# A change to a kernel

A Trainium2 kernel in raw Bass. Each change is traced through the code before it is run; then its result is given, and at the end why.

## The inputs

From the reference program:

~~~python
kernel_name = 'mk_gnn_preln_d1_gnn_r64_351d08'
_drawn_inputs = setup_inputs
def setup_inputs(seed: int=0):
    np.random.seed(seed)
    _w = jnp.asarray
    def _rec_inputs():
        import jax
        import jax.numpy as jnp
        _gk = jax.random.key(seed)
        x = -0.0001006 + 1 * jax.random.normal(jax.random.fold_in(_gk, 1), (100000, 96), jnp.float32)
        src = jax.random.randint(jax.random.fold_in(_gk, 2), (25000,), 0, 100000, jnp.int32)
        dst = jax.random.randint(jax.random.fold_in(_gk, 3), (25000,), 0, 100000, jnp.int32)
        _o = jnp.argsort(dst, stable=True)
        src = src[_o]
        dst = dst[_o]
        edge_attr_64 = 0.000189758 + 1.00013 * jax.random.normal(jax.random.fold_in(_gk, 11), (25000, 64), jnp.float32)
        return (x, src, dst, edge_attr_64)
    x, src, dst, edge_attr_64 = _rec_inputs()
    def _L0_gnn_setup():
        import jax, jax.numpy as jnp
        import numpy as np
        N, E = (50000, 12500)
        NODE_DIM, EDGE_DIM = (96, 64)
        IN_DIM = 2 * NODE_DIM + EDGE_DIM
        key = jax.random.key(seed)
        k = jax.random.split(key, 7)
        h = jax.random.normal(k[0], (N, NODE_DIM), dtype=jnp.float32)
        edge_index = jax.random.randint(k[1], (2, E), 0, N, dtype=jnp.int64)
        edge_attr = jax.random.normal(k[2], (E, EDGE_DIM), dtype=jnp.float32)
        s = 1.0 / np.sqrt(IN_DIM)
        W_e = jax.random.uniform(k[3], (IN_DIM, NODE_DIM), jnp.float32, -s, s)
        b_e = jax.random.uniform(k[4], (NODE_DIM,), jnp.float32, -s, s)
        W_n = jax.random.uniform(k[5], (IN_DIM, NODE_DIM), jnp.float32, -s, s)
        b_n = jax.random.uniform(k[6], (NODE_DIM,), jnp.float32, -s, s)
        return {'h': h, 'edge_index': edge_index, 'edge_attr': edge_attr, 'W_e': W_e, 'b_e': b_e, 'W_n': W_n, 'b_n': b_n}
    _L0_gnn_all = _L0_gnn_setup()
    _L0_gnn_in = {k: v for k, v in _L0_gnn_all.items() if k in ('W_e', 'b_e', 'W_n', 'b_n')}
    del _L0_gnn_all
    return {'x': x, 'src': src, 'dst': dst, 'edge_attr_64': edge_attr_64, 'L0_gnn_W_e': _L0_gnn_in['W_e'], 'L0_gnn_b_e': _L0_gnn_in['b_e'], 'L0_gnn_W_n': _L0_gnn_in['W_n'], 'L0_gnn_b_n': _L0_gnn_in['b_n']}
def setup_inputs(seed=0):
    import zlib
    import numpy as np
    out = dict(_drawn_inputs(seed))
    spreads = {}
    factors = {'L0_gnn_b_e': 28.764, 'L0_gnn_b_n': 21.866}
    for name, (base, spread) in spreads.items():
        noise = np.random.default_rng([zlib.crc32(name.encode()), seed]).standard_normal(out[name].shape)
        drawn = base * np.exp(spread * noise) if base else spread * noise
        out[name] = jnp.asarray(drawn.astype(out[name].dtype))
    for name, factor in factors.items():
        out[name] = (out[name] * factor).astype(out[name].dtype)
    return out
~~~

## The kernel

This version passes the check below. Parts that the changes do not touch are left out, as marked.

~~~python
import concourse.bass as bass
from concourse import mybir
from contextlib import ExitStack
FP32 = mybir.dt.float32
I32 = mybir.dt.int32
ALU = mybir.AluOpType
ACT = mybir.ActivationFunctionType
AX = mybir.AxisListType
P = 128
NODES, D = 100000, 96
EDGES, DE = 25000, 64
IN = 2 * D + DE
TILES = -(-EDGES // P)
TB = 4
STEPS = TILES // TB
LAST_EDGES = EDGES - (TILES - 1) * P
R = 16
CHUNK = P * R
ROWS = 2 * TB + R
NS = 4
OUTER = (STEPS - 1) // NS
BY_DVE = 2
PAD = float(1 << 20)
AHEAD = 2
EPS = 1e-5
SLACK = AHEAD * CHUNK - (TB - 1) * (CHUNK // TB)
assert STEPS * TB == TILES and OUTER * NS + 1 == STEPS and STEPS * CHUNK >= NODES > (STEPS - 1) * CHUNK
def build(nc, x, src, dst, edge_attr, w_e, b_e, w_n, b_n, out, count_table):
    ctx = ExitStack()
    with ctx:
        def sb(name, shape, dt=FP32):
            return ctx.enter_context(nc.sbuf_tensor(name, shape, dt))
        def pb(name, shape):
            return ctx.enter_context(nc.psum_tensor(name, shape, FP32))
        def sem(name):
            return ctx.enter_context(nc.semaphore(name))
        def sems(name):
            return [sem(f"{name}{u}") for u in range(NS)]
        ident = sb("ident", [P, P])
        ones = sb("ones", [P, P])
# ... lines 41 to 61 left out
        scatter_idx = [sb(f"scatter_idx{u}", [P, TB], I32) for u in range(NS)]
        node_x = [sb(f"node_x{u}", [P, R, D]) for u in range(NS)]
        node_out = [sb(f"node_out{u}", [P, R, D]) for u in range(NS)]
        edge_x = [sb(f"edge_x{u}", [P, TB, 2, D]) for u in range(NS)]
        concat = [sb(f"concat{u}", [P, TB, IN]) for u in range(NS)]
# ... lines 67 to 69 left out
        rstd = [sb(f"rstd{u}", [P, ROWS]) for u in range(NS)]
# ... lines 71 to 130 left out
        node_stored = sems("node_stored")
        scattered = sems("scattered")
        gather_idx_ready = sem("gather_idx_ready")
        stats_done = sem("stats_done")
        parts_done = sem("parts_done")
        diff_sq_done = sem("diff_sq_done")
        var_done = sem("var_done")
        log_var_done = sem("log_var_done")
        rough_done = sem("rough_done")
        newton1_done = sem("newton1_done")
        newton2_done = sem("newton2_done")
        rstd_done = sem("rstd_done")
        shift_done = sem("shift_done")
        edge_norm_done = sem("edge_norm_done")
        dve_norm_done = sem("dve_norm_done")
        node_norm_done = sem("node_norm_done")
        base_done = sem("base_done")
        node_sum_done = sem("node_sum_done")
        trans_done = [sem(f"trans_done{h}") for h in range(2)]
        trans_out = [sem(f"trans_out{h}") for h in range(2)]
# ... lines 151 to 169 left out
        r_later_done = sem("r_later_done")
        r_sum_done = sem("r_sum_done")
        r_mask_done = sem("r_mask_done")
        r_idx_done = sem("r_idx_done")
        r_gathered = sem("r_gathered")
        r_clamped = sem("r_clamped")
        r_inv_done = sem("r_inv_done")
        r_new_done = sem("r_new_done")
        block = ctx.enter_context(nc.Block())
        def steps(eng, step, tail, peeled=2):
            for i in range(NS * peeled):
                step(i, i // NS, i % NS)
            with eng.Fori(peeled, OUTER) as o:
                for u in range(NS):
                    step(o * NS + u, o, u)
            for i in range(STEPS - 1, STEPS + tail):
                step(i, i // NS, i % NS)
        def back(i, o, u, n):
            return i - n, o - (1 if n % NS > u else 0) - n // NS, (u - n) % NS
        def runs_step(i):
            return not isinstance(i, int) or 0 <= i < STEPS
        def runs_rows(i):
            return not isinstance(i, int) or -1 <= i < STEPS
        def ends(i, passed):
            return isinstance(i, int) and i >= STEPS + passed and i - 2 < STEPS
        def wait(eng, semaphore, value):
            if not isinstance(value, int) or value > 0:
                eng.wait_ge(semaphore, value)
        def chunk_of(t, i):
            if isinstance(i, int):
                first = min(i * CHUNK, NODES - CHUNK)
                return t[first:first + CHUNK, :].rearrange("(p r) d -> p r d", p=P)
            v = t[0:(STEPS - 1) * CHUNK, :].rearrange("(c p r) d -> c p r d", p=P, r=R)
            return v[bass.ds(i, 1), :, :, :].rearrange("a p r d -> (a p) r d")
        def load_index_rows(eng, n, t, shift_by, loaded):
            half = P * P
            full = (TILES - 1) * P
            k = LAST_EDGES - shift_by
            eng.dma_start(index_rows[:, n, 0, :], t[shift_by:shift_by + half].rearrange("(t e) -> t e", e=P)).then_inc(loaded, 16)
            eng.wait_ge(padding_done, 1)
            eng.dma_start(index_rows[0:TILES - 1 - P, n, 1, :],
                          t[half + shift_by:full + shift_by].rearrange("(t e) -> t e", e=P)).then_inc(loaded, 16)
            eng.dma_start(index_rows[TILES - 1 - P:TILES - P, n, 1, 0:k],
                          t[full + shift_by:EDGES].rearrange("(a e) -> a e", a=1)).then_inc(loaded, 16)
        @block.sync
        def _(sp):
            load_index_rows(sp, 0, dst, 0, dst_rows_loaded)
            def step(i, o, u):
                n, on, un = back(i, o, u, 1)
                tail = (STEPS - 1) * TB * P
                if runs_step(n):
                    wait(sp, trans_done[1], n - NS + 1)
                    if isinstance(n, int) and n == STEPS - 1:
                        m = (TB - 1) * P
                        sp.dma_start(concat[un][:, 0:TB - 1, 2 * D:IN],
                                     edge_attr[tail:tail + m, :].rearrange("(t p) f -> p t f", p=P)).then_inc(edge_loaded[un], 16)
                        sp.dma_start(concat[un][0:LAST_EDGES, TB - 1, 2 * D:IN],
                                     edge_attr[tail + m:EDGES, :]).then_inc(edge_loaded[un], 16)
                    else:
                        ev = edge_attr[0:tail, :].rearrange("(b t p) f -> b p t f", t=TB, p=P)
                        e_src = ev[n, :, :, :] if isinstance(n, int) else ev[bass.ds(n, 1), :, :, :].rearrange("a p t f -> (a p) t f")
                        sp.dma_start(concat[un][:, :, 2 * D:IN], e_src).then_inc(edge_loaded[un], 16)
                j, oj, uj = back(i, o, u, NS)
                if runs_step(j):
                    wait(sp, node_sum_done, j + 1)
                    if isinstance(j, int) and j == STEPS - 1:
                        sp.wait_ge(node_stored[(j - 1) % NS], 16 * ((j - 1) // NS + 1))
                    sp.dma_start(chunk_of(out, j), node_out[uj][:, :, :]).then_inc(node_stored[uj], 16)
                if runs_step(i):
                    sp.dma_start(node_x[u][:, :, :], chunk_of(x, i)).then_inc(node_loaded[u], 16)
                if isinstance(i, int) and i == 0:
                    load_index_rows(sp, 2, dst, 1, next_rows_loaded)
                k, ok, uk = back(i, o, u, 2)
                if runs_step(k):
                    wait(sp, same_done, k - NS + 1)
                    across = dst_across[uk][:, :, :].rearrange("p t e -> p (t e)")
                    dv = dst[0:tail].rearrange("(b e) -> b e", e=TB * P)
                    if isinstance(k, int) and k == STEPS - 1:
                        d_src, across = dst[tail:EDGES], across[:, 0:EDGES - tail]
                    else:
                        d_src = dv[k, :] if isinstance(k, int) else dv[bass.ds(k, 1), :].rearrange("a e -> (a e)")
                    sp.dma_start(across, d_src.partition_broadcast(P)).then_inc(across_loaded[uk], 16)
            steps(sp, step, NS)
            for u in range(NS):
                sp.wait_ge(node_stored[u], 16 * ((STEPS - 1 - u) // NS + 1))
        @block.gpsimd
        def _(pool):
# ... lines 257 to 264 left out
            nc.gpsimd.affine_select(out=later[:, :], in_=ones[:, :], compare_op=ALU.is_gt, fill=0.0, base=0,
                                    pattern=[[-1, P]], channel_multiplier=1).then_inc(const_done, 1)
            def step(i, o, u):
                if runs_step(i):
                    wait(pool, gather_idx_ready, i + 1)
                    wait(pool, base_done, i - NS + 1)
                    pool.sem_inc(pool_go, 1)
                    for t in range(TB):
                        for side in range(2):
                            nc.gpsimd.indirect_dma_start(
                                out=edge_x[u][:, t, side, :], out_offset=None, in_=x,
                                in_offset=bass.IndirectOffsetOnAxis(ap=gather_idx[u][:, t, side:side + 1], axis=0),
                            ).then_inc(gathered[u], 16)
                lag = NS + 2
                j, oj, uj = back(i, o, u, lag)
                if runs_step(j):
                    wait(pool, final_done, j + 1)
                    for n in range(AHEAD + 1 if isinstance(j, int) and j == 0 else 1):
                        c, oc, uc = back(i, o, u, lag - AHEAD + n)
                        if runs_step(c):
                            pool.wait_ge(node_stored[uc], oc * 16 + 16)
                    pool.sem_inc(pool_go, 1)
                    for t in range(TB):
                        nc.gpsimd.indirect_dma_start(
                            out=out, in_=final[uj][:, t, :], in_offset=None,
                            out_offset=bass.IndirectOffsetOnAxis(ap=scatter_idx[uj][:, t:t + 1], axis=0),
                            bounds_check=NODES - 1, oob_is_err=False).then_inc(scattered[uj], 16)
            steps(pool, step, NS + 2)
            for u in range(NS):
                pool.wait_ge(scattered[u], 16 * TB * ((STEPS - 1 - u) // NS + 1))
            pool.wait_ge(flag_done, 1)
            bad = pool.value_load(flag[0:1, 0:1], min_val=0, max_val=1)
            with pool.If(bad != 0):
                pool.wait_ge(r_zeroed, 1)
                pool.dma_start(count_table.rearrange("(p n) a -> p (n a)", p=80), zeros).then_inc(r_written, 16)
                with pool.Fori(0, TILES) as t:
# ... lines 301 to 310 left out
                    pool.wait_ge(r_written, t * 16 + 32)
                with pool.Fori(0, TILES) as t:
                    pool.wait_ge(r_idx_done, t + TILES + 1)
                    pool.sem_inc(pool_go, 1)
# ... lines 315 to 327 left out
        def _(act):
            load_index_rows(act, 1, src, 0, src_rows_loaded)
            for n, w in enumerate((w_e, w_n)):
                act.dma_start(weights[:, :, n * D:(n + 1) * D], w.rearrange("(b p) d -> p b d", p=P)).then_inc(weights_loaded, 16)
            for n, b in enumerate((b_e, b_n)):
                act.dma_start(bias[:, n * D:(n + 1) * D], b.rearrange("(a d) -> a d", a=1)).then_inc(weights_loaded, 16)
            nc.scalar.preload_act_table_set("natural_log_exp_and_others")
            def norm_nodes(u, us, lo, hi):
                for r in range(lo, hi):
                    c = 2 * TB + r
                    last = nc.scalar.activation(node_out[u][:, r, :], node_x[u][:, r, :], ACT.Relu,
                                                bias=shift[us][:, c:c + 1], scale=rstd[us][:, c:c + 1])
                return last
            def sigmoid(n):
                wait(act, log_gate_done, n + 1)
                wait(act, message_done, n)
                nc.scalar.activation(gate[:, :, :], log_gate[:, :, :], ACT.Exp).then_inc(gate_done, 1)
            def step(i, o, u):
                k, ok, uk = back(i, o, u, 1)
                j, oj, uj = back(i, o, u, 2)
                m, om, um = back(i, o, u, 3)
                if runs_step(m) and not ends(i, 1):
                    sigmoid(m)
                if runs_rows(k):
                    wait(act, shift_done, k + 2)
                if runs_step(k):
                    wait(act, trans_done[1], k - NS + 1)
                    wait(act, base_done, k - NS + 1)
                    for t in range(TB):
                        for side in range(2):
                            c = 2 * t + side
                            last = nc.scalar.activation(concat[uk][:, t, side * D:(side + 1) * D], edge_x[uk][:, t, side, :],
                                                        ACT.Relu, bias=shift[uk][:, c:c + 1], scale=rstd[uk][:, c:c + 1])
                    last.then_inc(edge_norm_done, 1)
                if runs_step(i):
                    wait(act, node_stored[u], o * 16)
                    norm_nodes(u, uk, 0, 4)
                if runs_step(k):
                    for h in range(2):
                        wait(act, trans_done[h], k + 1)
                        wait(act, z_done, k)
                        nc.scalar.activation(concat_t[:, h, :, :, :], trans_ps[h][:, :, :, :], ACT.Copy).then_inc(trans_out[h], 1)
                if runs_step(j):
                    wait(act, z_done, j + 1)
                    wait(act, log1p_done, j)
                    nc.scalar.activation(magnitude[:, :, :], z_ps[uj % 2][:, :, 0:2 * D], ACT.Abs).then_inc(magnitude_done, 1)
                if runs_step(i):
                    norm_nodes(u, uk, 4, 5)
                if runs_step(j):
                    wait(act, magnitude_done, j + 1)
                    nc.scalar.activation(magnitude[:, :, :], magnitude[:, :, :], ACT.Exp, scale=-1.0).then_inc(decay_done, 1)
                if runs_step(i):
                    norm_nodes(u, uk, 5, 6)
                if runs_step(j):
                    wait(act, decay_done, j + 1)
                    wait(act, softplus_done, j)
                    nc.scalar.activation(log1p[:, :, :], magnitude[:, :, :], ACT.Ln, bias=1.0).then_inc(log1p_done, 1)
                if runs_step(i):
                    norm_nodes(u, uk, 6, R - BY_DVE - 3)
                if runs_rows(i):
                    wait(act, var_done, i + 2)
                    nc.scalar.activation(log_var[:, :], var96[:, :], ACT.Ln, scale=1.0 / D).then_inc(log_var_done, 1)
                if runs_step(i):
                    norm_nodes(u, uk, R - BY_DVE - 3, R - BY_DVE - 2)
                if runs_rows(i):
                    wait(act, log_var_done, i + 2)
                    nc.scalar.activation(rough[:, :], log_var[:, :], ACT.Exp, scale=-0.5).then_inc(rough_done, 1)
                if runs_step(i):
                    norm_nodes(u, uk, R - BY_DVE - 2, R - BY_DVE).then_inc(node_norm_done, 1)
                if ends(i, 0):
                    sigmoid(j)
            step(-1, -1, NS - 1)
            steps(act, step, 2)
        @block.vector
        def _(dve):
            nc.vector.memset(index_rows[:, 0:3:2, 1, :], int(PAD))
            nc.vector.memset(index_rows[:, 1, 1, :], 0).then_inc(padding_done, 1)
            nc.vector.memset(dst_col[:, 0:1], -1.0).then_inc(padding_done, 1)
            nc.vector.memset(gather_f[:, TILES:, :], 0.0).then_inc(padding_done, 1)
            nc.vector.memset(stats[:, 0:2 * TB, :], 1.0).then_inc(padding_done, 1)
            nc.vector.memset(messages[:, :, D:D + 1], 1.0).then_inc(message_ones_done, 1)
# ... lines 409 to 418 left out
            dve.wait_ge(gather_f_done, 2)
            def gather_columns(i, u):
                cols4 = bass.ds(i * TB, TB) if not isinstance(i, int) else slice(i * TB, (i + 1) * TB)
                nc.vector.tensor_copy(gather_idx[u][:, :, :], gather_f[:, cols4, :]).then_inc(gather_idx_ready, 1)
            for u in range(NS):
                gather_columns(u, u)
            def direct_way():
                links = [0]
                def link(ins):
                    links[0] += 1
                    ins.then_inc(check_done, 1)
                    dve.wait_ge(check_done, links[0])
                dve.wait_ge(next_rows_loaded, 48)
                nc.vector.tensor_copy(index_rows_f[:, 2, :, :], index_rows[:, 2, :, :]).then_inc(rows_f_done, 1)
                nc.vector.tensor_copy(dst_col[:, 1:1 + TILES], cols_ps[0][:, 0:TILES]).then_inc(cols_read, 1)
                dve.wait_ge(const_done, 6)
                dve.wait_ge(rows_f_done, 3)
                link(nc.vector.tensor_copy(limit[:, :], limit_i[:, :]))
                dst_r, next_r = index_rows_f[:, 0, :, :], index_rows_f[:, 2, :, :]
                nc.vector.tensor_tensor(broken[:, :, :], dst_r, next_r, ALU.is_gt)
                link(nc.vector.tensor_scalar(real[:, :, :], dst_r, PAD, None, ALU.is_lt))
                for b in range(2):
                    nc.vector.scalar_tensor_tensor(out=ahead[:, b, :], in0=dst_r[:, b, :], scalar=limit[:, b:b + 1],
                                                   in1=real[:, b, :], op0=ALU.is_ge, op1=ALU.mult)
                link(nc.vector.tensor_tensor(runs[:, :], dst_r[:, :, 0], dst_r[:, :, P - 1], ALU.is_equal))
                link(nc.vector.tensor_tensor(broken[:, :, :], broken[:, :, :], ahead[:, :, :], ALU.add))
                link(nc.vector.tensor_tensor(runs[:, :], runs[:, :], real[:, :, 0], ALU.mult))
                nc.vector.tensor_reduce(broken_sum[:, :], broken[:, :, :], AX.XY, ALU.add)
                link(nc.vector.tensor_reduce(runs_sum[:, :], runs[:, :], AX.X, ALU.add))
                nc.vector.tensor_tensor(violations[:, :], broken_sum[:, :], runs_sum[:, :], ALU.add).then_inc(violations_done, 1)
                dve.wait_ge(cols_read, 1)
                dve.wait_ge(cols_done, 3)
                nc.vector.tensor_tensor(next_col[:, :], dst_col[:, 1:1 + TILES], cols_ps[2][:, 0:TILES],
                                        ALU.is_equal).then_inc(cols_read, 1)
                dve.wait_ge(violations_summed, 1)
                link(nc.vector.tensor_scalar(skip[:, :], r_ps[:, 0:1], 0.5, None, ALU.is_gt))
                nc.vector.tensor_copy(flag[:, :], skip[:, :]).then_inc(flag_done, 1)
                dve.wait_ge(cols_read, 2)
                link(nc.vector.tensor_scalar(next_col[:, :], next_col[:, :], skip[:, 0:1], PAD, ALU.max, ALU.mult))
                link(nc.vector.tensor_tensor(scatter_f[:, :], next_col[:, :], dst_col[:, 1:1 + TILES], ALU.add))
            def tiles_of(i, first=0):
                if isinstance(i, int):
                    return slice(i * TB + first, i * TB + first + TB)
                return bass.ds(i * TB + first, TB)
            def node_stats(u, lo, hi):
                for r in range(lo, hi):
                    last = nc.vector.bn_stats(stats[:, 2 * TB + r, :], node_x[u][:, r, :])
                return last
            def counts(m, om, um):
                wait(dve, sum_done, m + 1)
                nc.vector.tensor_scalar(count[:, :], sum_ps[:, :, D], 1.0, None, ALU.max).then_inc(count_done, 1)
                wait(dve, scattered[um], om * (16 * TB))
                nc.vector.tensor_copy(scatter_idx[um][:, :], scatter_f[:, tiles_of(m)])
            def inverse_counts(m):
                wait(dve, count_done, m + 1)
                nc.vector.reciprocal(inv_count[:, :], count[:, :]).then_inc(inv_done, 1)
            def rows_to_write(m, um, lo, hi):
                wait(dve, inv_done, m + 1)
                for t in range(lo, hi):
                    last = nc.vector.scalar_tensor_tensor(out=final[um][:, t, :], in0=sum_ps[:, t, 0:D],
                                                          scalar=inv_count[:, t:t + 1], in1=base[um % 2][:, t, :],
                                                          op0=ALU.mult, op1=ALU.add)
                if hi == TB:
                    last.then_inc(final_done, 1)
            def message(n):
                wait(dve, gate_done, n + 1)
                wait(dve, softplus_done, n + 1)
                nc.vector.tensor_tensor(messages[:, tiles_of(n), 0:D], gate[:, :, :], softplus[:, :, :],
                                        ALU.mult).then_inc(message_done, 1)
            def equality(n, on, un):
                wait(dve, across_loaded[un], on * 16 + 16)
                wait(dve, sum_done, n)
                for prev in range(2):
                    col = dst_col[:, tiles_of(n, 1 - prev)].unsqueeze(2).to_broadcast([P, TB, P])
                    last = nc.vector.tensor_tensor(same[:, prev, :, :], dst_across[un][:, :, :], col, ALU.is_equal)
                last.then_inc(same_done, 1)
            def step(i, o, u):
                k, ok, uk = back(i, o, u, 1)
                j, oj, uj = back(i, o, u, 2)
                m, om, um = back(i, o, u, 3)
                c, oc, uc = back(i, o, u, -1)
                now = runs_step(c)
                edge_turn = runs_step(m) and not ends(i, 1)
                if now:
                    dve.wait_ge(node_loaded[uc], oc * 16 + 16)
                if runs_rows(k):
                    wait(dve, rough_done, k + 2)
                    nc.vector.tensor_tensor(rough_sq[:, :], rough[:, :], rough[:, :], ALU.mult).then_inc(newton1_done, 1)
                    if now:
                        node_stats(uc, 0, 1)
                    wait(dve, newton1_done, k + 2)
                    nc.vector.scalar_tensor_tensor(out=correction[:, :], in0=rough_sq[:, :], scalar=-0.5 / D, in1=var96[:, :],
                                                   op0=ALU.mult, op1=ALU.mult).then_inc(newton2_done, 1)
                    if now:
                        node_stats(uc, 1, 2)
                    wait(dve, newton2_done, k + 2)
                    wait(dve, node_norm_done, k - NS + 2)
                    nc.vector.scalar_tensor_tensor(out=rstd[uk][:, :], in0=correction[:, :], scalar=1.5, in1=rough[:, :],
                                                   op0=ALU.add, op1=ALU.mult).then_inc(rstd_done, 1)
                    if now:
                        node_stats(uc, 2, 3)
                    wait(dve, rstd_done, k + 2)
                    nc.vector.scalar_tensor_tensor(out=shift[uk][:, :], in0=mean2[uk][:, :], scalar=-0.5, in1=rstd[uk][:, :],
                                                   op0=ALU.mult, op1=ALU.mult).then_inc(shift_done, 1)
                elif now:
                    node_stats(uc, 0, 3)
                if runs_step(j):
                    wait(dve, final_done, j - 1)
                    wait(dve, edge_norm_done, j + 1)
                    nc.vector.tensor_tensor(base[uj % 2][:, :, :], edge_x[uj][:, :, 1, :], concat[uj][:, :, D:2 * D],
                                            ALU.add).then_inc(base_done, 1)
                if runs_step(k):
                    wait(dve, node_norm_done, k + 1)
                    wait(dve, dve_norm_done, k + 1)
                    nc.vector.scalar_tensor_tensor(out=node_out[uk][:, :, :], in0=node_out[uk][:, :, :], scalar=0.0,
                                                   in1=node_x[uk][:, :, :], op0=ALU.max, op1=ALU.add).then_inc(node_sum_done, 1)
                if runs_step(i):
                    wait(dve, shift_done, k + 2)
                    wait(dve, node_stored[u], o * 16)
                    for r in range(R - BY_DVE, R):
                        s = 2 * TB + r
                        last = nc.vector.tensor_scalar(node_out[u][:, r, :], node_x[u][:, r, :], rstd[uk][:, s:s + 1],
                                                       shift[uk][:, s:s + 1], ALU.mult, ALU.add)
                    last.then_inc(dve_norm_done, 1)
                if edge_turn:
                    equality(m, om, um)
                    message(m)
                if now:
                    last = node_stats(uc, 3, R)
                if runs_step(i):
                    dve.wait_ge(gathered[u], o * (16 * 2 * TB) + 16 * 2 * TB)
                    for r in range(2 * TB):
                        last = nc.vector.bn_stats(stats[:, r, :], edge_x[u][:, r // 2, r % 2, :])
                if runs_rows(i):
                    last.then_inc(stats_done, 1)
                n = i + NS
                if runs_step(i) and (not isinstance(n, int) or n < STEPS):
                    gather_columns(n, u)
                if edge_turn:
                    counts(m, om, um)
                if runs_rows(i):
                    wait(dve, stats_done, i + 2)
                    nc.vector.tensor_tensor(half_diff[:, :], stats[:, :, 1], stats[:, :, 4], ALU.subtract).then_inc(parts_done, 1)
                    nc.vector.scalar_tensor_tensor(out=sq_sum[:, :], in0=stats[:, :, 2], scalar=D * EPS, in1=stats[:, :, 5],
                                                   op0=ALU.add, op1=ALU.add).then_inc(parts_done, 1)
                    nc.vector.tensor_tensor(mean2[u][:, :], stats[:, :, 1], stats[:, :, 4], ALU.add).then_inc(parts_done, 1)
                if edge_turn:
                    inverse_counts(m)
                if runs_rows(i):
                    wait(dve, parts_done, i * 3 + 6)
                    nc.vector.tensor_tensor(diff_sq[:, :], half_diff[:, :], half_diff[:, :], ALU.mult).then_inc(diff_sq_done, 1)
                if edge_turn:
                    rows_to_write(m, um, 0, 2)
                if runs_rows(i):
                    wait(dve, diff_sq_done, i + 2)
                    nc.vector.scalar_tensor_tensor(out=var96[:, :], in0=diff_sq[:, :], scalar=D / 4.0, in1=sq_sum[:, :],
                                                   op0=ALU.mult, op1=ALU.add).then_inc(var_done, 1)
                if edge_turn:
                    rows_to_write(m, um, 2, TB)
                if runs_step(j):
                    wait(dve, log1p_done, j + 1)
                    wait(dve, gate_done, j)
                    nc.vector.scalar_tensor_tensor(out=log_gate[:, :, :], in0=z_ps[uj % 2][:, :, 0:D], scalar=0.0,
                                                   in1=log1p[:, :, 0:D], op0=ALU.min, op1=ALU.subtract
                                                   ).then_inc(log_gate_done, 1)
                if runs_step(j):
                    wait(dve, message_done, j)
                    nc.vector.scalar_tensor_tensor(out=softplus[:, :, :], in0=z_ps[uj % 2][:, :, D:2 * D], scalar=0.0,
                                                   in1=log1p[:, :, D:2 * D], op0=ALU.max, op1=ALU.add
                                                   ).then_inc(softplus_done, 1)
                if ends(i, 0):
                    equality(j, oj, uj)
                    message(j)
                    counts(j, oj, uj)
                    inverse_counts(j)
                    rows_to_write(j, uj, 0, TB)
            step(-1, -1, NS - 1)
            direct_way()
            steps(dve, step, 2)
            bad = dve.value_load(flag[0:1, 0:1], min_val=0, max_val=1)
            def tile_indices(t, n):
                dst_t = dst_col[:, bass.ds(t + 1, 1)]
                dve.wait_ge(r_written, n * 16 + 16)
                nc.vector.tensor_scalar(diag, ident[:, :], dst_t, None, ALU.mult).then_inc(r_diag_done, 1)
                dve.wait_ge(r_across_done, n + 1)
                nc.vector.tensor_scalar(r_same, r_ps[:, P:2 * P], dst_t, None, ALU.is_equal).then_inc(r_same_done, 1)
                dve.wait_ge(r_same_done, n + 1)
                nc.vector.tensor_tensor(r_later, r_same, later[:, :], ALU.mult).then_inc(r_later_done, 1)
                dve.wait_ge(r_sum_done, n + 1)
                nc.vector.tensor_scalar(r_mask[:, :], r_ps[:, D + 1:D + 2], 0.5, PAD, ALU.is_gt, ALU.mult).then_inc(r_mask_done, 1)
                nc.vector.tensor_scalar(r_gather_f[:, :], dst_t, float(NODES - 1), None, ALU.min).then_inc(r_mask_done, 1)
                dve.wait_ge(r_mask_done, n * 2 + 2)
                nc.vector.tensor_copy(r_gather[:, :], r_gather_f[:, :])
                nc.vector.tensor_tensor(r_scatter[:, :], r_mask[:, :], dst_t, ALU.add).then_inc(r_idx_done, 1)
            with dve.If(bad != 0):
                nc.vector.memset(zeros, 0.0).then_inc(r_zeroed, 1)
                with dve.Fori(0, TILES) as t:
                    tile_indices(t, t)
                    dve.wait_ge(r_gathered, t * 16 + 16)
                    nc.vector.tensor_tensor(r_count_new[:, :], r_count[:, :], r_ps[:, D:D + 1], ALU.add).then_inc(r_new_done, 1)
                with dve.Fori(0, TILES) as t:
                    tile_indices(t, t + TILES)
                    dve.wait_ge(r_gathered, t * 32 + 16 * TILES + 32)
                    nc.vector.tensor_scalar(r_count_new[:, :], r_count[:, :], 1.0, None, ALU.max).then_inc(r_clamped, 1)
                    dve.wait_ge(r_clamped, t + 1)
                    nc.vector.reciprocal(r_inv[:, :], r_count_new[:, :]).then_inc(r_inv_done, 1)
                    dve.wait_ge(r_inv_done, t + 1)
                    nc.vector.scalar_tensor_tensor(out=r_row_new[:, :], in0=r_ps[:, 0:D], scalar=r_inv[:, 0:1], in1=r_row[:, :],
                                                   op0=ALU.mult, op1=ALU.add).then_inc(r_new_done, 1)
        @block.tensor
        def _(pe):
# ... lines 630 to 640 left out
            def sums(j):
# ... lines 642 to 644 left out
                for t in range(TB):
# ... lines 646 to 651 left out
                    last = nc.tensor.matmul(sum_ps[:, t, :], same[:, 1, t, :], prev, start=False, stop=True)
                last.then_inc(sum_done, 1)
            def step(i, o, u):
                k, ok, uk = back(i, o, u, 1)
                if runs_step(k):
                    wait(pe, edge_norm_done, k + 1)
                    pe.wait_ge(edge_loaded[uk], ok * 16 + (32 if isinstance(k, int) and k == STEPS - 1 else 16))
                    for h in range(2):
                        wait(pe, trans_out[h], k)
                        for t in range(2):
                            for b in range(2):
                                last = nc.tensor.transpose(trans_ps[h][:, t, b, :], concat[uk][:, 2 * h + t, b * P:(b + 1) * P],
                                                           ident[:, :])
                        last.then_inc(trans_done[h], 1)
                m = i - 3
                if runs_step(m) and not ends(i, 1):
                    sums(m)
                if runs_step(k):
                    wait(pe, softplus_done, k - 1)
                    for h in range(2):
                        wait(pe, trans_out[h], k + 1)
                        for t in range(2):
                            z = z_ps[uk % 2][:, 2 * h + t, 0:2 * D]
                            nc.tensor.matmul(z, ones[0:1, :], bias[0:1, :], start=True, stop=False)
                            for b in range(2):
                                last = nc.tensor.matmul(z, concat_t[:, h, t, b, :], weights[:, b, :], start=False, stop=(b == 1))
                    last.then_inc(z_done, 1)
                if ends(i, 0):
                    sums(i - 2)
# ... lines 681 to 683 left out
            def tile_sums(t, n):
                pe.wait_ge(r_diag_done, n + 1)
                nc.tensor.matmul(r_ps[:, P:2 * P], ones[:, :], diag, start=True, stop=True).then_inc(r_across_done, 1)
                pe.wait_ge(r_later_done, n + 1)
                m = messages[:, bass.ds(t, 1), :].rearrange("p a c -> p (a c)")
                nc.tensor.matmul(r_ps[:, 0:D + 1], r_same, m, start=True, stop=True)
                nc.tensor.matmul(r_ps[:, D + 1:D + 2], r_later, ones[:, 0:1], start=True, stop=True).then_inc(r_sum_done, 1)
# ... lines 691 to 695 left out
_INS = ["x", "src", "dst", "edge_attr_64", "L0_gnn_W_e", "L0_gnn_b_e", "L0_gnn_W_n", "L0_gnn_b_n"]
def kernel(**inputs):
# ... lines 698 to 703 left out
    for name in _INS:
        a = _np.ascontiguousarray(inputs[name])
        arrays[f"in_{name}"] = a
        args.append(nc.dram_tensor(f"in_{name}", a.shape, _mybir.dt.from_np(a.dtype), kind="ExternalInput").ap())
    out = nc.dram_tensor("out", (NODES, D), FP32, kind="ExternalOutput").ap()
    count_table = nc.dram_tensor("count_table", (NODES, 1), FP32, kind="Internal").ap()
# ... lines 710 to 712 left out
~~~

## The check

Each version is built for the chip and then run in the instruction-level simulator with its race detector on. The run must end, and the outputs must be finite and agree with the reference within bounds. A version can fail by a data race, a semaphore race, a deadlock, NaN or inf, wrong values, a read of memory that it has not written, or a refusal by the build. The simulator fills memory that was never written with NaN and refuses most reads of bytes that still belong to an earlier tile. The race detector takes semaphore waits and drains, with what follows from them, as order. Queue order serves between TensorE's matmuls and transposes, except in the row-tile case below; on another engine it does not order a compute instruction's write after an earlier compute instruction's read, whatever the distance. It also counts as data races, when nothing orders them, two engines on one PSUM bank and 32-partition quadrant, reads included; two matmuls from different row tiles of one tiling mode into one bank and quadrant; and two Pool instructions in which different Q7 cores both read or both write the same 16 partitions, the cores being counted from each operand's start partition. A wait on an engine's compute instruction covers its earlier compute instructions. Most reads of SBUF or PSUM bytes last written under another tensor's name are refused, padding included.

## Change 1, to the kernel above

~~~diff
--- before.py
+++ after.py
@@ -21,6 +21,7 @@
 OUTER = (STEPS - 1) // NS
 BY_DVE = 2
 PAD = float(1 << 20)
+LEAD = 2
 AHEAD = 2
 EPS = 1e-5
 SLACK = AHEAD * CHUNK - (TB - 1) * (CHUNK // TB)
@@ -176,20 +177,23 @@
         r_inv_done = sem("r_inv_done")
         r_new_done = sem("r_new_done")
         block = ctx.enter_context(nc.Block())
-        def steps(eng, step, tail, peeled=2):
+        def steps(eng, step, tail, peeled=2, until=OUTER):
             for i in range(NS * peeled):
                 step(i, i // NS, i % NS)
-            with eng.Fori(peeled, OUTER) as o:
+            with eng.Fori(peeled, until) as o:
                 for u in range(NS):
                     step(o * NS + u, o, u)
-            for i in range(STEPS - 1, STEPS + tail):
+            for i in range(until * NS, STEPS + tail):
                 step(i, i // NS, i % NS)
         def back(i, o, u, n):
             return i - n, o - (1 if n % NS > u else 0) - n // NS, (u - n) % NS
         def runs_step(i):
             return not isinstance(i, int) or 0 <= i < STEPS
         def runs_rows(i):
-            return not isinstance(i, int) or -1 <= i < STEPS
+            return not isinstance(i, int) or -LEAD <= i < STEPS
+        def first_steps(step):
+            for i in range(-LEAD, 0):
+                step(i, i // NS, i % NS)
         def ends(i, passed):
             return isinstance(i, int) and i >= STEPS + passed and i - 2 < STEPS
         def wait(eng, semaphore, value):
@@ -215,7 +219,7 @@
         def _(sp):
             load_index_rows(sp, 0, dst, 0, dst_rows_loaded)
             def step(i, o, u):
-                n, on, un = back(i, o, u, 1)
+                n, on, un = back(i, o, u, LEAD)
                 tail = (STEPS - 1) * TB * P
                 if runs_step(n):
                     wait(sp, trans_done[1], n - NS + 1)
@@ -239,7 +243,7 @@
                     sp.dma_start(node_x[u][:, :, :], chunk_of(x, i)).then_inc(node_loaded[u], 16)
                 if isinstance(i, int) and i == 0:
                     load_index_rows(sp, 2, dst, 1, next_rows_loaded)
-                k, ok, uk = back(i, o, u, 2)
+                k, ok, uk = back(i, o, u, LEAD + 1)
                 if runs_step(k):
                     wait(sp, same_done, k - NS + 1)
                     across = dst_across[uk][:, :, :].rearrange("p t e -> p (t e)")
@@ -346,10 +350,11 @@
                 k, ok, uk = back(i, o, u, 1)
                 j, oj, uj = back(i, o, u, 2)
                 m, om, um = back(i, o, u, 3)
+                n, on, un = back(i, o, u, 1 - LEAD)
                 if runs_step(m) and not ends(i, 1):
                     sigmoid(m)
                 if runs_rows(k):
-                    wait(act, shift_done, k + 2)
+                    wait(act, shift_done, k + 1 + LEAD)
                 if runs_step(k):
                     wait(act, trans_done[1], k - NS + 1)
                     wait(act, base_done, k - NS + 1)
@@ -359,9 +364,9 @@
                             last = nc.scalar.activation(concat[uk][:, t, side * D:(side + 1) * D], edge_x[uk][:, t, side, :],
                                                         ACT.Relu, bias=shift[uk][:, c:c + 1], scale=rstd[uk][:, c:c + 1])
                     last.then_inc(edge_norm_done, 1)
-                if runs_step(i):
-                    wait(act, node_stored[u], o * 16)
-                    norm_nodes(u, uk, 0, 4)
+                if runs_step(n):
+                    wait(act, node_stored[un], on * 16)
+                    norm_nodes(un, uk, 0, 4)
                 if runs_step(k):
                     for h in range(2):
                         wait(act, trans_done[h], k + 1)
@@ -371,32 +376,32 @@
                     wait(act, z_done, j + 1)
                     wait(act, log1p_done, j)
                     nc.scalar.activation(magnitude[:, :, :], z_ps[uj % 2][:, :, 0:2 * D], ACT.Abs).then_inc(magnitude_done, 1)
-                if runs_step(i):
-                    norm_nodes(u, uk, 4, 5)
+                if runs_step(n):
+                    norm_nodes(un, uk, 4, 5)
                 if runs_step(j):
                     wait(act, magnitude_done, j + 1)
                     nc.scalar.activation(magnitude[:, :, :], magnitude[:, :, :], ACT.Exp, scale=-1.0).then_inc(decay_done, 1)
-                if runs_step(i):
-                    norm_nodes(u, uk, 5, 6)
+                if runs_step(n):
+                    norm_nodes(un, uk, 5, 6)
                 if runs_step(j):
                     wait(act, decay_done, j + 1)
                     wait(act, softplus_done, j)
                     nc.scalar.activation(log1p[:, :, :], magnitude[:, :, :], ACT.Ln, bias=1.0).then_inc(log1p_done, 1)
-                if runs_step(i):
-                    norm_nodes(u, uk, 6, R - BY_DVE - 3)
+                if runs_step(n):
+                    norm_nodes(un, uk, 6, R - BY_DVE - 3)
                 if runs_rows(i):
-                    wait(act, var_done, i + 2)
+                    wait(act, var_done, i + 1 + LEAD)
                     nc.scalar.activation(log_var[:, :], var96[:, :], ACT.Ln, scale=1.0 / D).then_inc(log_var_done, 1)
-                if runs_step(i):
-                    norm_nodes(u, uk, R - BY_DVE - 3, R - BY_DVE - 2)
+                if runs_step(n):
+                    norm_nodes(un, uk, R - BY_DVE - 3, R - BY_DVE - 2)
                 if runs_rows(i):
-                    wait(act, log_var_done, i + 2)
+                    wait(act, log_var_done, i + 1 + LEAD)
                     nc.scalar.activation(rough[:, :], log_var[:, :], ACT.Exp, scale=-0.5).then_inc(rough_done, 1)
-                if runs_step(i):
-                    norm_nodes(u, uk, R - BY_DVE - 2, R - BY_DVE).then_inc(node_norm_done, 1)
+                if runs_step(n):
+                    norm_nodes(un, uk, R - BY_DVE - 2, R - BY_DVE).then_inc(node_norm_done, 1)
                 if ends(i, 0):
                     sigmoid(j)
-            step(-1, -1, NS - 1)
+            first_steps(step)
             steps(act, step, 2)
         @block.vector
         def _(dve):
@@ -496,28 +501,30 @@
                 k, ok, uk = back(i, o, u, 1)
                 j, oj, uj = back(i, o, u, 2)
                 m, om, um = back(i, o, u, 3)
-                c, oc, uc = back(i, o, u, -1)
+                c, oc, uc = back(i, o, u, -LEAD)
+                n, on, un = back(i, o, u, 1 - LEAD)
+                d, od, ud = back(i, o, u, 2 - LEAD)
                 now = runs_step(c)
                 edge_turn = runs_step(m) and not ends(i, 1)
                 if now:
                     dve.wait_ge(node_loaded[uc], oc * 16 + 16)
                 if runs_rows(k):
-                    wait(dve, rough_done, k + 2)
+                    wait(dve, rough_done, k + 1 + LEAD)
                     nc.vector.tensor_tensor(rough_sq[:, :], rough[:, :], rough[:, :], ALU.mult).then_inc(newton1_done, 1)
                     if now:
                         node_stats(uc, 0, 1)
-                    wait(dve, newton1_done, k + 2)
+                    wait(dve, newton1_done, k + 1 + LEAD)
                     nc.vector.scalar_tensor_tensor(out=correction[:, :], in0=rough_sq[:, :], scalar=-0.5 / D, in1=var96[:, :],
                                                    op0=ALU.mult, op1=ALU.mult).then_inc(newton2_done, 1)
                     if now:
                         node_stats(uc, 1, 2)
-                    wait(dve, newton2_done, k + 2)
-                    wait(dve, node_norm_done, k - NS + 2)
+                    wait(dve, newton2_done, k + 1 + LEAD)
+                    wait(dve, node_norm_done, k - NS + 1 + LEAD)
                     nc.vector.scalar_tensor_tensor(out=rstd[uk][:, :], in0=correction[:, :], scalar=1.5, in1=rough[:, :],
                                                    op0=ALU.add, op1=ALU.mult).then_inc(rstd_done, 1)
                     if now:
                         node_stats(uc, 2, 3)
-                    wait(dve, rstd_done, k + 2)
+                    wait(dve, rstd_done, k + 1 + LEAD)
                     nc.vector.scalar_tensor_tensor(out=shift[uk][:, :], in0=mean2[uk][:, :], scalar=-0.5, in1=rstd[uk][:, :],
                                                    op0=ALU.mult, op1=ALU.mult).then_inc(shift_done, 1)
                 elif now:
@@ -527,17 +534,17 @@
                     wait(dve, edge_norm_done, j + 1)
                     nc.vector.tensor_tensor(base[uj % 2][:, :, :], edge_x[uj][:, :, 1, :], concat[uj][:, :, D:2 * D],
                                             ALU.add).then_inc(base_done, 1)
-                if runs_step(k):
-                    wait(dve, node_norm_done, k + 1)
-                    wait(dve, dve_norm_done, k + 1)
-                    nc.vector.scalar_tensor_tensor(out=node_out[uk][:, :, :], in0=node_out[uk][:, :, :], scalar=0.0,
-                                                   in1=node_x[uk][:, :, :], op0=ALU.max, op1=ALU.add).then_inc(node_sum_done, 1)
-                if runs_step(i):
-                    wait(dve, shift_done, k + 2)
-                    wait(dve, node_stored[u], o * 16)
+                if runs_step(d):
+                    wait(dve, node_norm_done, d + 1)
+                    wait(dve, dve_norm_done, d + 1)
+                    nc.vector.scalar_tensor_tensor(out=node_out[ud][:, :, :], in0=node_out[ud][:, :, :], scalar=0.0,
+                                                   in1=node_x[ud][:, :, :], op0=ALU.max, op1=ALU.add).then_inc(node_sum_done, 1)
+                if runs_step(n):
+                    wait(dve, shift_done, k + 1 + LEAD)
+                    wait(dve, node_stored[un], on * 16)
                     for r in range(R - BY_DVE, R):
                         s = 2 * TB + r
-                        last = nc.vector.tensor_scalar(node_out[u][:, r, :], node_x[u][:, r, :], rstd[uk][:, s:s + 1],
+                        last = nc.vector.tensor_scalar(node_out[un][:, r, :], node_x[un][:, r, :], rstd[uk][:, s:s + 1],
                                                        shift[uk][:, s:s + 1], ALU.mult, ALU.add)
                     last.then_inc(dve_norm_done, 1)
                 if edge_turn:
@@ -551,13 +558,12 @@
                         last = nc.vector.bn_stats(stats[:, r, :], edge_x[u][:, r // 2, r % 2, :])
                 if runs_rows(i):
                     last.then_inc(stats_done, 1)
-                n = i + NS
-                if runs_step(i) and (not isinstance(n, int) or n < STEPS):
-                    gather_columns(n, u)
+                if runs_step(i) and (not isinstance(i, int) or i + NS < STEPS):
+                    gather_columns(i + NS, u)
                 if edge_turn:
                     counts(m, om, um)
                 if runs_rows(i):
-                    wait(dve, stats_done, i + 2)
+                    wait(dve, stats_done, i + 1 + LEAD)
                     nc.vector.tensor_tensor(half_diff[:, :], stats[:, :, 1], stats[:, :, 4], ALU.subtract).then_inc(parts_done, 1)
                     nc.vector.scalar_tensor_tensor(out=sq_sum[:, :], in0=stats[:, :, 2], scalar=D * EPS, in1=stats[:, :, 5],
                                                    op0=ALU.add, op1=ALU.add).then_inc(parts_done, 1)
@@ -565,12 +571,12 @@
                 if edge_turn:
                     inverse_counts(m)
                 if runs_rows(i):
-                    wait(dve, parts_done, i * 3 + 6)
+                    wait(dve, parts_done, i * 3 + 3 + 3 * LEAD)
                     nc.vector.tensor_tensor(diff_sq[:, :], half_diff[:, :], half_diff[:, :], ALU.mult).then_inc(diff_sq_done, 1)
                 if edge_turn:
                     rows_to_write(m, um, 0, 2)
                 if runs_rows(i):
-                    wait(dve, diff_sq_done, i + 2)
+                    wait(dve, diff_sq_done, i + 1 + LEAD)
                     nc.vector.scalar_tensor_tensor(out=var96[:, :], in0=diff_sq[:, :], scalar=D / 4.0, in1=sq_sum[:, :],
                                                    op0=ALU.mult, op1=ALU.add).then_inc(var_done, 1)
                 if edge_turn:
@@ -592,9 +598,9 @@
                     counts(j, oj, uj)
                     inverse_counts(j)
                     rows_to_write(j, uj, 0, TB)
-            step(-1, -1, NS - 1)
+            first_steps(step)
             direct_way()
-            steps(dve, step, 2)
+            steps(dve, step, 2, until=OUTER - 1)
             bad = dve.value_load(flag[0:1, 0:1], min_val=0, max_val=1)
             def tile_indices(t, n):
                 dst_t = dst_col[:, bass.ds(t + 1, 1)]
~~~

### Trace

1. Diff in order.
- `LEAD = 2` is added.
- `steps` gets `until`; its tail starts at `until * NS`.
- `runs_rows` starts at -LEAD; `first_steps` runs i = -2 and -1.
- SP: the `edge_attr` load lags by 2 and the `dst_across` load by 3.
- ACT: node normalising moves from chunk i to n = i+1; waits on `shift_done`, `var_done`, `log_var_done` are rebased.
- DVE: statistics go to chunk c = i+2, normalising to n = i+1, the node sum to d = i; row waits are rebased; `gather_columns` has a new condition; the vector loop ends at `until=OUTER - 1`.

2. Constants: TILES = 196, STEPS = 49, OUTER = 12. `back` with n = -2 has residue 2 and floor -1: u = 0,1 give o, u = 2,3 give o+1, slot (u+2)%4. With n = -1, only u = 3 gives o+1. With n = 0 all stays the same. `first_steps` passes (-2, -1, 2) and (-1, -1, 3). The indices are consistent.

3. Are the first trips correctly counted? DVE step -2: c = 0, oc = 0, so it waits for `node_loaded[0]` at 16. k = -3 fails `runs_rows`, so the `elif now` branch runs rows 0 to 3, then 3 to R. `last` is set and `stats_done` becomes 1; the wait is -2+1+2 = 1. `parts_done` wait: -6+3+6 = 3, after three increments. `diff_sq_done` waits 1; `var_done` becomes 1. The edge rows of `stats` hold the 1.0 memset, so they stay finite.

4. ACT step -2 waits `var_done` 1, then `log_var_done` 1, and raises `rough_done` to 1. DVE step -1: k = -2 waits `rough_done` 1 and the Newton semaphores at 1; the `node_norm_done` wait is -2-4+3 = -3 and is skipped. `rstd[2]` is written, and `shift[2]` from it and `mean2[2]`, which step -2 wrote at u = 2. Then n = 0 waits `shift_done` 1 and normalises `node_out[0]` with slot 2, holding the statistics of chunk 0. ACT step -1 does likewise, with un = 0 and on = 0.

5. Middle trip, DVE step 20: statistics for 22, normalise 21, sum 20, rows of k = 19. Row 19 was formed in step 19 from edges 19 and node chunk 21. ACT step 20 waits `shift_done` 22; rows -2 to 19 are 22 increments. Edge columns (chunk 19) and node columns (chunk 21) share that row, as intended.

6. Is `rstd[uk]` overwritten under a reader? Row 23 reuses slot 3 and waits `node_norm_done` 23-4+3 = 22, that is chunk 21 normalised. That increment is on ACT's last node instruction of step 20, after the edge normalise, so it covers both ACT readers. DVE's own reads carry `dve_norm_done`, waited on in step 21 at d+1 = 22. This closes by explicit waits rather than queue order.

7. Node buffers. The sum of d = 20 waits `node_norm_done` 21 and `dve_norm_done` 21, both produced during step 19. The normalise of chunk 21 into `node_out[1]` waits `node_stored[1]` at on*16 = 80, the five stores of chunks 1, 5, 9, 13, 17. `node_x[1]` is reloaded by SP only after `wait(sp, node_sum_done, j + 1)`, which covers the statistics, both normalises and the sum.

8. WAR on `stats`, `var96`, `rough`: step i+1 writes `stats` after the `parts_done` wait of step i, which covers its three readers. `var96` is rewritten after `rough_done` and `newton2_done` were waited on, so ACT's and DVE's reads are finished. ACT rewrites `rough` only after the next `var_done`, which follows the DVE readers.

9. Could the longer prefetch deadlock? DVE step i needs `node_loaded` of i+2, from SP step i+2. That step needs `node_sum_done` i-1 (sum of i-2, DVE step i-2), `trans_done[1]` i-3 (PE step i-3), and SP step i+1's `same_done` i-5 (equality of i-6, DVE step i-3). All lie in earlier steps. The `node_stored` wait of ACT and DVE step i needs SP step i+1, whose store of i-3 needs the sum from DVE step i-3. `node_norm_done` i+1 needs ACT step i-1, which needs `var_done` i+2 from DVE step i-1. No cycle. Pool's gather of step i needs `base_done` i-3, from DVE step i-2; its preceding scatter needs stores up to SP step i-1.

10. SP lag: PE step i waits for `edge_loaded` of i-1 from SP step i+1; that has no need of PE step i. Equality of i-3 in DVE step i needs SP step i. Slot reuse keeps its `trans_done` and `same_done` guards, indexed by the chunk itself. `edge_loaded[0]` for chunk 48 still gets 32 extra, at SP step 50; the last across load is at i = 51, within the tail to 52.

11. Ends. The DVE loop covers o = 2..10, i = 8..43, so c reaches 45; integers 44 to 50 follow. c = 48 falls in i = 46; at 47 `now` is false and `last` comes from the edge `bn_stats`. `gather_columns` runs to i = 44, chunk 48, so `gather_idx_ready` reaches 49, which Pool's last wait needs. ACT's loop to 47 has n up to 48, with un = 0, on = 12, correct. `shift_done` ends at 51 and ACT step 49 waits 48+3 = 51. `rough_done` also ends at 51. DVE step 48 sums chunk 48 after `node_norm_done` 49 from ACT step 47.

12. DVE tail: step 49 does m = 46 and then j = 47; step 50 does j = 48. `across` for 47 comes at SP step 50 and for 48 at SP step 51, needing `same_done` 45, from step 47. No circular need.

13. Start-up with `direct_way`: it follows `first_steps` and needs `next_rows_loaded` from SP step 0; DVE step -1 needs `node_loaded[1]` from SP step 1. SP reaches that with only `padding_done` to wait on, raised before. Semaphore order: each reuse of `node_loaded[u]` or `node_stored[u]` follows a wait on the earlier full count, matching the Trainium skill's rule that only the full DMA increment shows landing.

14. The sums code and the fallback views are partly left out; the diff does not alter their counters. The riskiest new access is the reuse of `rstd[uk]` with two steps of lead, closed by `wait(dve, node_norm_done, k - NS + 1 + LEAD)`. No fault was found, so a clean run with right values is expected.

Verdict before the run: it passes the check (chance of passing: 90 in 100).

### Result

The version passed the check.

## Why change 1 passed

A near version deadlocked:

~~~text
DeadlockException: Deadlock detected!
simulate(): machine quiescent with 5 timeline(s) still parked — deadlock:
  The program has branches, so an instruction said to be still to come may never run.
  Core 0: DVE is stuck at I-2577 (EventSemaphore, just before kernel.py:513): node_loaded1 (Sem116) is 192 and must be >= 208. Everything found on this core that adds to it has run; SP I-150 (DMACopy, kernel.py:243) is the last in program order.
[cut]
~~~

From that version to this one:

~~~diff
--- before.py
+++ after.py
@@ -178,11 +178,11 @@
         r_new_done = sem("r_new_done")
         block = ctx.enter_context(nc.Block())
-        def steps(eng, step, tail, peeled=2):
+        def steps(eng, step, tail, peeled=2, until=OUTER):
             for i in range(NS * peeled):
                 step(i, i // NS, i % NS)
-            with eng.Fori(peeled, OUTER) as o:
+            with eng.Fori(peeled, until) as o:
                 for u in range(NS):
                     step(o * NS + u, o, u)
-            for i in range(STEPS - 1, STEPS + tail):
+            for i in range(until * NS, STEPS + tail):
                 step(i, i // NS, i % NS)
         def back(i, o, u, n):
@@ -601,5 +601,5 @@
             first_steps(step)
             direct_way()
-            steps(dve, step, 2)
+            steps(dve, step, 2, until=OUTER - 1)
             bad = dve.value_load(flag[0:1, 0:1], min_val=0, max_val=1)
             def tile_indices(t, n):
~~~

The place most easily broken is the end of the DVE loop. Inside `Fori`, `i` is symbolic, so `runs_step` returns true without testing the upper bound. DVE now looks two chunks ahead: `c, oc, uc = back(i, o, u, -LEAD)`. With `steps(dve, step, 2)` the loop would run to o = 11, u = 3, so i = 47 and c = 49, a chunk that does not exist (STEPS = 49, last chunk 48). There uc = 1 and oc = 12, so `dve.wait_ge(node_loaded[uc], oc * 16 + 16)` asks for 208. Slot 1 is loaded for chunks 1, 5, ..., 45: twelve loads, 192. The near version's message prints exactly these numbers: `node_loaded1` is 192 and must be at least 208, with nothing left that adds to it.

`steps(dve, step, 2, until=OUTER - 1)` ends the loop at i = 43, where c is at most 45. Steps 44 to 50 follow as Python integers from `range(until * NS, STEPS + tail)`, so at i = 47 `runs_step(49)` is false and `now` drops out.

ACT looks only one chunk ahead. Its loop still runs to 47, where n = 48 is a real chunk, so it keeps the default. The deciding rule comes from the code: a symbolic index passes `runs_step` and `runs_rows` unchecked, and a wait needs its increments.

On a chip. No chip run of this version is shown, and a pass in the simulator leaves that open.

The trace in hindsight. Step 11 decided it: the DVE loop covers i = 8 to 43, c reaches 45, c = 48 falls in integer step 46, and `now` is false at 47. It did not spell out what the old bound would do (c = 49, a wait for 208 against 192), which is what the near version's run shows. Step 14 named the reuse of `rstd[uk]` as the riskiest access; step 6's count of 22 for it recounts correctly, but the near run points at the loop bound instead. The pass settles, for the simulator, the slot reuse and cross-engine order of steps 6 to 10. Step 14 also notes partly left-out code, which the diff does not alter.

To carry over. When a change makes an engine look further ahead inside a loop with a symbolic index, compute the furthest chunk reached on the loop's last trip and check that it exists, because `runs_step` filters only Python integers.
